# A change to a kernel

A Trainium2 kernel in Tile. Each change is traced through the code before it is run; then its result is given, and at the end why.

## The inputs

From the reference program:

~~~python
kernel_name = 'mk_adj_resnorm_d2_adj_512_8be6e3'
def setup_inputs(seed: int = 0):
    np.random.seed(seed)
    _w = jnp.asarray
    def _rec_inputs():
        import jax
        import jax.numpy as jnp
        _gk = jax.random.key(seed)
        x = -0.001547 + 1.001 * jax.random.normal(jax.random.fold_in(_gk, 1), (128, 128, 512), jnp.float32)
        _w = (1.0 + jnp.arange(128, dtype=jnp.float32)) ** -0.5
        _w = _w / _w.mean()
        _pij = jnp.clip(0.125 * _w[:, None] * _w[None, :], 0.0, 1.0)
        _a = jax.random.uniform(jax.random.fold_in(_gk, 2), (128, 128)) < _pij
        _a = jnp.logical_or(_a, jnp.swapaxes(_a, -1, -2))
        _a = jnp.logical_or(_a, jnp.eye(128, dtype=bool))
        _af = _a.astype(jnp.float32)
        _af = _af * jax.random.uniform(jax.random.fold_in(_gk, 3), (128, 128), jnp.float32, 0.05, 0.237401)
        adj = _af
        return x, adj
    x, adj = _rec_inputs()
    def _L0_gnn_setup():
        import jax, jax.numpy as jnp
        import numpy as np
        key = jax.random.key(seed)
        k1, k2, k3, k4 = jax.random.split(key, 4)
        B, D, N = (4, 128, 512)
        scale = 1.0 / np.sqrt(2 * D)
        x = jax.random.normal(k1, (B, D, N), dtype=jnp.float32)
        W1 = jax.random.normal(k2, (D, D), dtype=jnp.float32) * scale
        W2 = jax.random.normal(k3, (D, D), dtype=jnp.float32) * scale
        b = jax.random.normal(k4, (D,), dtype=jnp.float32) * scale
        return {'x': x, 'W1': W1, 'W2': W2, 'b': b}
    _L0_gnn_all = _L0_gnn_setup()
    _L0_gnn_in = {k: v for k, v in _L0_gnn_all.items() if k in ('b', )}
    del _L0_gnn_all
    def _L1_gnn_setup():
        import jax, jax.numpy as jnp
        import numpy as np
        B, N, D, H = (16, 1025, 512, 8)
        LN_EPS = 1e-05
        def _make_mask(key, n):
            n_proto = n - 1
            adj = jax.random.bernoulli(key, 0.03, (n_proto, n_proto)).astype(jnp.float32)
            adj = jnp.clip(adj + adj.T + jnp.eye(n_proto, dtype=jnp.float32), 0.0, 1.0)
            mask = jnp.zeros((n, n), dtype=jnp.float32)
            mask = mask.at[0, :].set(1.0).at[:, 0].set(1.0)
            mask = mask.at[1:, 1:].set(adj)
            return mask
        key = jax.random.key(seed)
        ks = jax.random.split(key, 7)
        s = 1.0 / np.sqrt(D)
        return {'x': jax.random.normal(ks[0], (B, N, D), dtype=jnp.float32), 'w_qkv': jax.random.uniform(ks[1], (D, 3 * D), dtype=jnp.float32, minval=-s, maxval=s), 'w_proj': jax.random.uniform(ks[2], (D, D), dtype=jnp.float32, minval=-s, maxval=s), 'b_proj': jnp.zeros((D,), dtype=jnp.float32), 'ln_gamma': jnp.ones((D,), dtype=jnp.float32), 'ln_beta': jnp.zeros((D,), dtype=jnp.float32), 'attn_mask': _make_mask(ks[3], N)}
    _L1_gnn_all = _L1_gnn_setup()
    _L1_gnn_in = {k: v for k, v in _L1_gnn_all.items() if k in ('w_qkv', 'w_proj', 'b_proj', 'ln_gamma', 'ln_beta', )}
    del _L1_gnn_all
    return {
        "x": x,
        "adj": adj,
        "L0_gnn_b": _L0_gnn_in["b"],
        "L1_gnn_w_qkv": _L1_gnn_in["w_qkv"],
        "L1_gnn_w_proj": _L1_gnn_in["w_proj"],
        "L1_gnn_b_proj": _L1_gnn_in["b_proj"],
        "L1_gnn_ln_gamma": _L1_gnn_in["ln_gamma"],
        "L1_gnn_ln_beta": _L1_gnn_in["ln_beta"],
    }
~~~

## The kernel

This version passes the check below.

~~~python
from contextlib import ExitStack
import concourse.bass as bass
import concourse.tile as tile
from concourse import mybir
from concourse.bass import ds, ts
from concourse.masks import make_identity
from concourse._compat import with_exitstack
F32 = mybir.dt.float32
AF = mybir.ActivationFunctionType
ALU = mybir.AluOpType
AX = mybir.AxisListType
@with_exitstack
def kernel_body(
    ctx: ExitStack,
    tc: tile.TileContext,
    x: bass.AP,
    adj: bass.AP,
    l0_b: bass.AP,
    w_qkv: bass.AP,
    w_proj: bass.AP,
    b_proj: bass.AP,
    ln_gamma: bass.AP,
    ln_beta: bass.AP,
    out: bass.AP,
):
    nc = tc.nc
    B, P, D = x.shape
    H = 8
    HD = D // H
    KC = D // P
    G = 4
    GT = G * P
    HT = GT // 2
    HE = D // 2
    NG = B // G
    NP = H // 2
    Q = 4
    QS = P // Q
    LA = 10
    EPS = 1e-5
    SCALE = HD ** -0.5
    const = ctx.enter_context(tc.tile_pool(name="const", bufs=1))
    sb = ctx.enter_context(tc.tile_pool(name="sb", bufs=1))
    small = ctx.enter_context(tc.tile_pool(name="small", bufs=4))
    dram = ctx.enter_context(tc.tile_pool(name="dram", bufs=3, space=bass.MemoryType.DRAM))
    psum = ctx.enter_context(tc.tile_pool(name="psum", bufs=1, space=bass.MemoryType.PSUM))
    pin = tc.keep_in_program_order
    def pe(*args, **kwargs):
        pin(nc.tensor.matmul(*args, **kwargs))
    def tt(eng, dst, a, b, op):
        pin(eng.tensor_tensor(dst, a, b, op))
    adj_sb = const.tile([P, P], F32, name="adj_sb")
    pin(nc.sync.dma_start(out=adj_sb, in_=adj))
    bias0 = const.tile([P, 1], F32, name="bias0")
    pin(nc.sync.dma_start(out=bias0, in_=l0_b.unsqueeze(1)))
    def broadcast(queue, name, src):
        t = const.tile([P, D], F32, name=name)
        pin(queue.dma_start(out=t, in_=src.partition_broadcast(P)))
        return t
    xs, pairs = {}, {}
    def load(q, *queues):
        tag, bufs = ("o", 3) if 2 <= q <= 4 else ("x", 2)
        pairs[q] = t = sb.tile([P, 2, D], F32, tag=tag, name=f"x_{q}", bufs=bufs)
        for j, queue in enumerate(queues):
            pin(queue.dma_start(out=t[:, j], in_=x[2 * q + j]))
        if not queues:
            pin(nc.sync.dma_start(out=t, in_=x[ds(2 * q, 2)].rearrange("j p d -> p j d")))
        for j in range(2):
            xs[2 * q + j] = t[:, j]
    def weight_load(w, src, col1, col2, cols, width):
        rows = src.rearrange("(d c p) e -> d p c e", d=2, p=P)
        for i, d, col in ((0, 0, col1), (3, 0, col2), (1, 1, col1), (2, 1, col2)):
            pin(
                nc.sync.dma_start(
                    out=w[:, i, :, ds(cols, width)], in_=rows[d, :, :, ds(col + cols, width)]
                )
            )
    def weight_sums(w, cols, width):
        t = w[:, :, :, ds(cols, width)]
        b11, b21, b22, b12 = (t[:, i] for i in range(4))
        tt(nc.gpsimd, t[:, 4], b12, b11, ALU.subtract)
        tt(nc.gpsimd, t[:, 6], b22, b12, ALU.subtract)
        tt(nc.gpsimd, t[:, 5], b22, t[:, 4], ALU.subtract)
        tt(nc.gpsimd, t[:, 3], b21, t[:, 5], ALU.subtract)
    WQK = [P, 7, 2, D]
    wqk = sb.tile(WQK, F32, tag="wqk", name="wqk")
    wv = const.tile([P, 7, 2, HE], F32, name="wv")
    wp = const.tile([P, 7, 2, HE], F32, name="wp")
    for q in range(2):
        load(q, nc.scalar, nc.sync)
    be_bc = broadcast(nc.scalar, "be_bc", ln_beta)
    weight_load(wqk, w_qkv, 0, D, 0, HE)
    load(2)
    weight_load(wqk, w_qkv, 0, D, HE, HE)
    load(3)
    ident = const.tile([P, P], F32, name="ident")
    make_identity(nc, ident)
    mhalf = const.tile([P, 1], F32, name="mhalf")
    pin(nc.gpsimd.memset(mhalf, -0.5))
    ones = const.tile([1, P], F32, name="ones")
    pin(nc.gpsimd.memset(ones, 1.0))
    adjT = const.tile([P, P], F32, name="adjT")
    pt0 = psum.tile([P, P], F32, tag="po", name="pt0")
    pin(nc.tensor.transpose(pt0, adj_sb, ident))
    pin(nc.vector.tensor_copy(adjT, pt0))
    mask = const.tile([P, P], F32, name="mask")
    pin(nc.vector.tensor_scalar(mask, adj_sb, 0.0, -3.0e38, ALU.is_equal, ALU.mult))
    class Unit:
        def __init__(self, name, lefts, mm, out):
            self.name, self.lefts, self.mm, self.out = name, lefts, mm, out
            self.banks, self.snaps = {}, {}
        def product(self, i):
            bank, first = {1: (1, True), 6: (1, False), 7: (1, False), 2: (2, True),
                           5: (3, True), 3: (3, False), 4: (4, True)}[i]
            if first:
                self.banks[bank] = psum.tile(
                    [P, 2, HT], F32, tag=f"b{bank}", name=f"b{bank}_{self.name}"
                )
            self.mm(self.banks[bank], i - 1, self.lefts[i], first)
        def snap(self, k):
            t = sb.tile([P, 2, HT], F32, tag=f"u{k}", name=f"u{k}_{self.name}")
            pin(nc.scalar.copy(t, self.banks[1]))
            self.snaps[k] = t
        def result(self, half, col):
            bank, k = {(0, 0): (2, 1), (0, 1): (3, 2), (1, 0): (4, 3), (1, 1): (3, 3)}[half, col]
            pin(
                nc.vector.tensor_tensor(
                    self.out[half, col], self.banks[bank], self.snaps[k], ALU.add
                )
            )
    def left_sums(name, a11, a12, a21, a22):
        s = [
            sb.tile([P, 2, HT], F32, tag=f"{name[0]}s{k}", name=f"s{k}_{name}") for k in range(1, 5)
        ]
        return dict(zip((1, 2, 3, 4, 5, 6, 7), (a11, a12, s[3], a22, s[0], s[1], s[2]))), (
            (s[0], a21, a22, ALU.add),
            (s[1], s[0], a11, ALU.subtract),
            (s[2], a11, a21, ALU.subtract),
            (s[3], a12, s[1], ALU.subtract),
        )
    def run_sums(sums, eng=None):
        for dst, a, b, op in sums:
            tt(eng or nc.gpsimd, dst, a, b, op)
    def weight_stationary(w, cols):
        def mm(bank, i, left, first):
            for k in range(2):
                for c in range(2):
                    pe(
                        bank[:, k],
                        lhsT=w[:, i, c, ds(cols + k * P, P)],
                        rhs=left[:, c],
                        start=first and k == 0 and c == 0,
                        stop=True,
                        skip_group_check=True,
                    )
        return mm
    def tokens_stationary(w):
        def mm(bank, i, left, first):
            for k in range(2):
                for c in range(2):
                    pe(
                        bank[:, k],
                        lhsT=left[:, c, ts(k, P)],
                        rhs=w[:, i, c],
                        start=first and k == 0 and c == 0,
                        stop=True,
                        skip_group_check=True,
                    )
        return mm
    NC = 6
    stat_of = {}
    def bn(src, mv, k):
        st = small.tile([P, 6], F32, tag="st", name=f"st_{k}_{mv.name}")
        pin(nc.vector.bn_stats(st, src))
        pin(nc.vector.bn_aggr(mv[:, k], st))
    def finish_stats(mv, keys):
        n = len(keys)
        if n == 0:
            return
        sh = small.tile([P, NC], F32, tag="sh", name=f"sh_{mv.name}")
        pin(nc.vector.tensor_scalar(sh[:, :n], mv[:, :n, 0], -1.0, None, ALU.mult))
        rs = small.tile([P, NC], F32, tag="rs", name=f"rs_{mv.name}")
        pin(nc.gpsimd.tensor_scalar(rs[:, :n], mv[:, :n, 1], EPS, None, ALU.add))
        tt(nc.gpsimd, rs[:, :n], rs[:, :n], mhalf.to_broadcast([P, n]), ALU.pow)
        tt(nc.gpsimd, sh[:, :n], sh[:, :n], rs[:, :n], ALU.mult)
        for k, key in enumerate(keys):
            stat_of[key] = rs[:, k : k + 1], sh[:, k : k + 1]
    def normalize(dst, src, key):
        rs, sh = stat_of.pop(key)
        pin(nc.scalar.activation(dst, src, AF.Identity, bias=sh, scale=rs))
    pas, rr, xts, x1T, spill = {}, {}, {}, {}, {}
    def l0_mm(f, tag="pa"):
        pas[f] = psum.tile([P, D], F32, tag=tag, name=f"pa_{f}")
        pe(pas[f], lhsT=adjT, rhs=xs[f], start=True, stop=True)
    def l0_max(f):
        amax = small.tile([P, 1], F32, tag="amax", name=f"amax_{f}")
        pin(nc.vector.tensor_reduce(amax, pas.pop(f), AX.X, ALU.max))
        rr[f] = small.tile([P, 1], F32, tag="r", name=f"r_{f}")
        pin(nc.vector.tensor_scalar(rr[f], amax, bias0, 0.0, ALU.add, ALU.max))
    def l0_add(f):
        pin(nc.scalar.activation(xs[f], xs[f], AF.Identity, bias=rr.pop(f)))
    def l0_norm(f):
        normalize(xs[f], xs[f], ("y", f))
    def x1T_tile(g):
        if g not in x1T:
            x1T[g] = sb.tile([P, 2, KC, 2, Q, QS], F32, tag="x1T", name=f"x1T_{g}", bufs=2)
        return x1T[g]
    def l0_transpose(q):
        xts[q] = sb.tile([P, Q, KC, 2, QS], F32, tag="xt", name=f"xt_{q}", bufs=2)
        for j in range(2):
            pin(
                nc.vector.transpose(
                    xts[q][:, :, :, j].rearrange("p q c b -> p c q b"),
                    xs[2 * q + j].rearrange("p (c q a) -> p c q a", c=KC, q=Q),
                )
            )
    def l0_transpose_pe(f):
        g, h, j = place(f)
        ps = psum.tile([P, KC, P], F32, tag=f"pss{j % 2}", name=f"pt_{f}")
        for c in range(KC):
            pin(nc.tensor.transpose(ps[:, c], xs[f][:, ts(c, P)], ident))
        pin(
            nc.vector.tensor_copy(x1T_tile(g)[:, h, :, j].rearrange("p c i b -> p c (i b)"), ps)
        )
    def l0_move(q, parts):
        g, h = divmod(q, 2)
        t = x1T_tile(g)[:, h].rearrange("p c j i b -> p (c j) i b")
        for k in parts:
            i, r = divmod(k, Q)
            pin(
                nc.sync.dma_start(
                    out=t[ds(r * QS, QS), :, i],
                    in_=xts[q][ds(i * QS, QS), r].rearrange("p c j b -> p (c j) b"),
                )
            )
    def l0_beta(q):
        t = pairs[q]
        tt(nc.gpsimd, t, t, be_bc.unsqueeze(1).to_broadcast([P, 2, D]), ALU.add)
    def l0_spill(q):
        spill[q] = dram.tile([P, 2, D], F32, tag="spill", name=f"spill_{q}", bufs=14)
        pin(nc.sync.dma_start(out=spill[q], in_=pairs.pop(q)))
    x_lefts, qk, vs = {}, {}, {}
    def x_sums(g):
        t = x1T[g].rearrange("p h c j i b -> p h c (j i b)")
        blocks = [t[:, h, ds(2 * d, 2)] for h in range(2) for d in range(2)]
        x_lefts[g], sums = left_sums(f"x_{g}", *blocks)
        return sums
    def qk_unit(g, q):
        for h in range(2):
            qk[g, q, h] = sb.tile(
                [P, 2, 2, HT], F32, tag=f"qk{h}", name=f"qk_{g}_{q}_{h}", bufs=2 + h
            )
        out = {(h, c): qk[g, q, h][:, c] for h in range(2) for c in range(2)}
        return Unit(f"qk_{g}_{q}", x_lefts[g], weight_stationary(wqk, 2 * q * P), out)
    def v_unit(g):
        for h in range(2):
            vs[g, h] = sb.tile([P, 2, D], F32, tag="v", name=f"v_{g}_{h}", bufs=2)
        out = {(h, c): vs[g, h][:, :, ds(c * HE, HE)] for h in range(2) for c in range(2)}
        return Unit(f"v_{g}", x_lefts.pop(g), tokens_stationary(wv), out)
    pss, prob, psums, pT, pos, oT = {}, {}, {}, {}, {}, {}
    nmax = {}
    def place(b):
        g, j = divmod(b, G)
        return g, j // 2, j % 2
    def scores(b, banks=("pss0", "pss1")):
        g, h, jj = place(b)
        pss[b] = [
            psum.tile([P, NP, P], F32, tag=tag, name=f"pss{par}_{b}")
            for par, tag in enumerate(banks)
        ]
        for pr in range(NP):
            for par in range(2):
                t = qk[g, pr // 2, h][ds(par * HD, HD), :, pr % 2, ts(jj, P)]
                pe(pss[b][par][:, pr], lhsT=t[:, 0], rhs=t[:, 1], start=True, stop=True)
    def softmax_max(b):
        s = sb.tile([P, 2, NP, P], F32, tag="s", name=f"s_{b}", bufs=2)
        for par in range(2):
            pin(
                nc.vector.scalar_tensor_tensor(
                    s[:, par],
                    pss[b][par],
                    SCALE,
                    mask.unsqueeze(1).to_broadcast([P, NP, P]),
                    ALU.mult,
                    ALU.add,
                )
            )
        del pss[b]
        prob[b] = s.rearrange("p a h m -> p (a h) m")
        nmax[b] = small.tile([P, H], F32, tag="nmax", name=f"nmax_{b}")
        pin(nc.vector.tensor_reduce(nmax[b], prob[b], AX.X, ALU.max, negate=True))
    def softmax_exp(b, heads=range(H)):
        if 0 in heads:
            psums[b] = small.tile([P, H], F32, tag="sums", name=f"sums_{b}")
        for i in heads:
            pin(
                nc.scalar.activation(
                    prob[b][:, i],
                    prob[b][:, i],
                    AF.Exp,
                    bias=nmax[b][:, i : i + 1],
                    accum_out=psums[b][:, i : i + 1],
                )
            )
    def softmax_div(b):
        rec = small.tile([P, H], F32, tag="rec", name=f"rec_{b}")
        pin(nc.vector.reciprocal(rec, psums.pop(b)))
        p = prob[b]
        tt(nc.vector, p, p, rec.unsqueeze(2).to_broadcast([P, H, P]), ALU.mult)
    us, hops = {}, {}
    def prob_transpose(b):
        us[b] = u = sb.tile([P, Q, H, QS], F32, tag="pu", name=f"pu_{b}", bufs=2)
        pin(
            nc.vector.transpose(
                u.rearrange("p q h b -> p h q b"),
                prob.pop(b).rearrange("p h (q a) -> p h q a", q=Q),
            )
        )
    def prob_write(b):
        hops[b] = dram.tile([Q, QS, Q, H * QS], F32, tag="hop", name=f"hop_{b}")
        pin(
            nc.sync.dma_start(
                out=hops[b].rearrange("i a q f -> (i a) (q f)"),
                in_=us.pop(b).rearrange("p q h b -> p (q h b)"),
            )
        )
    def prob_read(b):
        hop = hops.pop(b)
        pT[b] = sb.tile([P, Q, H, QS], F32, tag="pT", name=f"pT_{b}", bufs=2)
        for q in range(Q):
            pin(
                nc.sync.dma_start(
                    out=pT[b][ds(q * QS, QS)].rearrange("a i h b -> a i (h b)"),
                    in_=hop[:, :, q].rearrange("i a f -> a i f"),
                )
            )
    def prob_move(b):
        prob_transpose(b)
        prob_write(b)
        prob_read(b)
    def attend(b, tag="po"):
        g, h, jj = place(b)
        v, t = vs[g, h], pT.pop(b)
        pos[b] = psum.tile([P, NP, P], F32, tag=tag, name=f"po_{b}")
        for pr in range(NP):
            for par in range(2):
                pe(
                    pos[b][ds(par * HD, HD), pr],
                    lhsT=v[:, jj, ds((2 * pr + par) * HD, HD)],
                    rhs=t[:, :, par * NP + pr],
                    start=True,
                    stop=True,
                )
    def attend_copy(b):
        g, h, jj = place(b)
        if jj == 0:
            oT[g, h] = sb.tile([P, KC, HT], F32, tag="oT", name=f"oT_{g}_{h}", bufs=2)
        pin(nc.scalar.copy(oT[g, h][:, :, ts(jj, P)], pos.pop(b)))
    o_lefts, os_ = {}, {}
    def o_sums(g):
        blocks = [oT[g, h][:, ds(2 * d, 2)] for h in range(2) for d in range(2)]
        o_lefts[g], sums = left_sums(f"o_{g}", *blocks)
        return sums
    def o_unit(g):
        for h in range(2):
            os_[g, h] = sb.tile([P, 2, D], F32, tag="o", name=f"o_{g}_{h}", bufs=3)
        out = {(h, c): os_[g, h][:, :, ds(c * HE, HE)] for h in range(2) for c in range(2)}
        return Unit(f"o_{g}", o_lefts[g], tokens_stationary(wp), out)
    def last_load():
        t = sb.tile(WQK, F32, tag="wqk", name="wlast")
        w = t[:, :2].rearrange("p a b e -> p (a b) e")
        pin(nc.sync.dma_start(out=w, in_=w_proj.rearrange("(c p) e -> p c e", p=P)))
        return w, t[:, 2:].rearrange("p a b e -> p (a b) e")
    def add_bias(dst, cols):
        pe(dst, lhsT=ones, rhs=bp_bc[0:1, cols], start=False, stop=True, skip_group_check=True)
    def last_project(b, w, tag):
        g, h, jj = place(b)
        ps = psum.tile([P, D], F32, tag=tag, name=f"pp_{b}")
        for c in range(KC):
            pe(
                ps,
                lhsT=oT[g, h][:, c, ts(jj, P)],
                rhs=w[:, c],
                start=c == 0,
                stop=True,
                skip_group_check=True,
            )
        add_bias(ps, slice(0, D))
        os_[b] = ps
    zs, xr = {}, {}
    def o_of(b):
        g, h, jj = place(b)
        return os_[b] if b in os_ else os_[g, h][:, jj]
    def tail_bias(q):
        g, h = divmod(q, 2)
        t = os_[g, h]
        tt(nc.gpsimd, t, t, bp_bc.unsqueeze(1).to_broadcast([P, 2, D]), ALU.add)
    def tail_reload(q):
        xr[q] = sb.tile([P, 2, D], F32, tag="xr", name=f"xr_{q}", bufs=2)
        pin(nc.sync.dma_start(out=xr[q], in_=spill.pop(q)))
        for j in range(2):
            rs_[2 * q + j] = xr[q][:, j]
    def tail_reload_one(b, place):
        rs_[b] = place
        pin(nc.sync.dma_start(out=place, in_=spill[b // 2][:, b % 2]))
    rs_, zp = {}, {}
    def tail_inner(q):
        zp[q] = sb.tile([P, 2, D], F32, tag="z", name=f"z_{q}")
        for j in range(2):
            b = 2 * q + j
            normalize(zp[q][:, j], o_of(b), ("o", b))
            zs[b] = rs_[b]
    def tail_residual(q):
        z, r, (g, h) = zp.pop(q), xr.pop(q), divmod(q, 2)
        rs_pair[q] = r
        tt(nc.gpsimd, z, z, ga_bc.unsqueeze(1).to_broadcast([P, 2, D]), ALU.mult)
        tt(nc.gpsimd, z, z, os_[g, h], ALU.add)
        tt(nc.gpsimd, r, r, z, ALU.add)
    def tail_outer(q):
        for b in (2 * q, 2 * q + 1):
            normalize(zs[b], zs[b], ("z", b))
    def tail_store(q):
        pair = rs_pair.pop(q)
        pin(nc.sync.dma_start(out=out[ds(2 * q, 2)].rearrange("j p d -> p j d"), in_=pair))
    rs_pair, ends = {}, {}
    class Rows:
        def __getitem__(self, b):
            return o_of(b)
    o_rows = Rows()
    def z_tile(b):
        q, j = divmod(b, 2)
        tag, bufs = {58: ("x", 2), 59: ("x", 2), 60: ("z", 1), 61: ("xt", 2)}.get(q, ("xs", 1))
        if tag == "xs":
            zs[b] = sb.tile([P, D], F32, tag=f"xs{b - B + G + 1}", name=f"z_{b}")
            return
        if q not in ends:
            ends[q] = sb.tile([P, 2, D], F32, tag=tag, name=f"zl_{q}", bufs=bufs)
        zs[b] = ends[q][:, j]
    def tail_inner_one(b):
        z_tile(b)
        normalize(zs[b], o_of(b), ("o", b))
    def tail_residual_one(b):
        tt(nc.gpsimd, zs[b], zs[b], ga_bc, ALU.mult)
        tt(nc.gpsimd, zs[b], zs[b], o_of(b), ALU.add)
        tt(nc.gpsimd, zs[b], zs[b], rs_.pop(b), ALU.add)
    def tail_fused(b, mean):
        z_tile(b)
        z, o, (rs, _) = zs[b], o_of(b), stat_of.pop(("o", b))
        stt = nc.vector.scalar_tensor_tensor
        pin(stt(z, o, mean, ga_bc, ALU.subtract, ALU.mult))
        pin(stt(z, z, rs, o, ALU.mult, ALU.add))
        tt(nc.vector, z, z, rs_.pop(b), ALU.add)
    def tail_outer_one(b):
        z = zs.pop(b)
        normalize(z, z, ("z", b))
        pin(nc.sync.dma_start(out=out[b], in_=z))
    def stats(name, *items):
        mv = small.tile([P, NC, 2], F32, tag="mv", name=f"mv_{name}")
        for k, (kind, b) in enumerate(items):
            bn({"o": o_of, "z": zs.get, "y": xs.get}[kind](b), mv, k)
        finish_stats(mv, items)
        return mv
    for f, tag in enumerate(("pa", "po", "b3", "b4")):
        l0_mm(f, tag)
    mv = [small.tile([P, NC, 2], F32, tag="mv", name=f"mv_first_{k}") for k in range(2)]
    for f in range(G):
        l0_max(f)
        l0_add(f)
        if f > 0:
            bn(xs[f - 1], mv[(f - 1) // 2], (f - 1) % 2)
        if f == 2:
            finish_stats(mv[0], [("y", 0), ("y", 1)])
    bn(xs[3], mv[1], 1)
    finish_stats(mv[1], [("y", 2), ("y", 3)])
    weight_sums(wqk, 0, HE)
    weight_sums(wqk, HE, HE)
    for f in range(G):
        l0_norm(f)
    for f in range(G):
        l0_transpose_pe(f)
    sums = x_sums(0)
    cur = qk_unit(0, 0)
    load(4)
    weight_load(wv, w_qkv, 2 * D, 2 * D + HE, 0, HE)
    cur.product(1)
    cur.snap(1)
    cur.product(2)
    run_sums(sums, nc.vector)
    for q in range(2):
        l0_beta(q)
        l0_spill(q)
    cur.result(0, 0)
    cur.product(6)
    cur.snap(2)
    cur.product(5)
    for f, tag in zip(range(G, 2 * G), ("pa", "po", "pss0", "pss1")):
        l0_mm(f, tag)
    for f in range(G, 2 * G):
        l0_max(f)
        l0_add(f)
    cur.product(4)
    cur.product(7)
    stats("second", *(("y", f) for f in range(G, 2 * G)))
    before = cur
    cur = qk_unit(0, 1)
    load(5)
    weight_load(wp, w_proj, 0, HE, 0, HE)
    ga_bc = broadcast(nc.sync, "ga_bc", ln_gamma)
    bp_bc = broadcast(nc.sync, "bp_bc", b_proj)
    weight_sums(wv, 0, HE)
    before.snap(3)
    before.result(1, 1)
    before.result(1, 0)
    for f in range(G, G + 2):
        l0_norm(f)
    cur.product(1)
    cur.snap(1)
    cur.product(2)
    cur.result(0, 0)
    before.product(3)
    before.result(0, 1)
    for f in range(G + 2, 2 * G):
        l0_norm(f)
    cur.product(6)
    cur.snap(2)
    cur.product(5)
    for q in range(2, 4):
        l0_transpose(q)
    for q in range(2, 4):
        l0_beta(q)
        l0_move(q, range(Q * Q))
    for f, tag in ((8, "pa"), (9, "po")):
        l0_mm(f, tag)
        l0_max(f)
        l0_add(f)
    for q in range(2, 4):
        l0_spill(q)
    cur.product(4)
    cur.product(7)
    stats("third", ("y", 8), ("y", 9))
    before = cur
    def tails(p):
        return [q if q >= 0 else None for q in (p - 3, p - 4, p - 5)]
    for p in range(B // 2 - 3):
        g, ph = divmod(p, 2)
        a, b = 2 * p, 2 * p + 1
        first = v_unit(0) if p == 0 else qk_unit(g + 1, ph)
        n = p + 4 if p + 4 < B // 2 else None
        f = p + 5 if p + 5 < B // 2 else None
        ta, tb, to = tails(p)
        mv = small.tile([P, NC, 2], F32, tag="mv", name=f"mv_{p}")
        keys = []
        def one(kind, src, q):
            for t in (2 * q, 2 * q + 1):
                bn(src[t], mv, len(keys))
                keys.append((kind, t))
        if p > 0:
            attend(a - 2)
            before.snap(3)
            attend_copy(a - 2)
            attend(b - 2, "pa")
            attend_copy(b - 2)
            scores(a)
            scores(b, ("po", "pa"))
        else:
            before.snap(3)
        before.result(1, 1)
        if ph == 0 and p > 0:
            run_sums(xsums[2:3])
        if ph == 0 and ta is not None:
            tail_bias(ta)
        if ph == 0 and g > 0:
            run_sums(o_sums(g - 1))
        if n is not None:
            for j in range(2):
                l0_norm(2 * n + j)
        if tb is not None:
            tail_inner(tb)
            tail_residual(tb)
        if p > 0:
            softmax_max(a)
        before.result(1, 0)
        if p > 0:
            softmax_max(b)
        first.product(1)
        first.snap(1)
        first.product(2)
        if p > 0:
            softmax_exp(a)
        first.result(0, 0)
        before.product(3)
        before.result(0, 1)
        if p == 0:
            scores(a)
            scores(b, ("po", "pa"))
            softmax_max(a)
            softmax_max(b)
            softmax_exp(a)
        if ph == 0 and p > 0:
            run_sums(xsums[3:])
        if n is not None:
            l0_transpose(n)
            l0_move(n, range(8))
            l0_beta(n)
        if ph == 1 and ta is not None:
            tail_bias(ta)
        first.product(6)
        softmax_exp(b, range(4))
        first.snap(2)
        softmax_exp(b, range(4, H))
        first.product(5)
        first.product(4)
        first.product(7)
        softmax_div(a)
        prob_transpose(a)
        prob_write(a)
        if n is not None:
            l0_move(n, range(8, 11))
        prob_read(a)
        if ph == 1 and tb is not None:
            one("z", zs, tb)
        if ph == 0 and ta is not None:
            one("o", o_rows, ta)
        first.snap(3)
        softmax_div(b)
        prob_transpose(b)
        prob_write(b)
        if n is not None:
            l0_move(n, range(11, 14))
        prob_read(b)
        first.result(1, 1)
        first.result(1, 0)
        if f is not None:
            for j in range(2):
                l0_mm(2 * f + j, f"pss{j}")
        if to is not None:
            tail_outer(to)
            tail_store(to)
        if n is not None:
            l0_move(n, range(14, 16))
            l0_spill(n)
        if ta is not None:
            tail_reload(ta)
        if p + 6 < B // 2:
            load(p + 6)
        if p == 0:
            weight_sums(wp, 0, HE)
            xsums = x_sums(1)
            run_sums(xsums[:3])
            second = qk_unit(1, 0)
        else:
            second = v_unit(g + 1) if ph else o_unit(g - 1)
        second.product(1)
        second.snap(1)
        second.product(2)
        if f is not None:
            for j in range(2):
                l0_max(2 * f + j)
                l0_add(2 * f + j)
        if ph == 0 and tb is not None:
            one("z", zs, tb)
        if ph == 1 and ta is not None:
            one("o", o_rows, ta)
        first.product(3)
        first.result(0, 1)
        second.product(6)
        second.snap(2)
        second.product(5)
        second.result(0, 0)
        second.product(4)
        second.product(7)
        if p == 0:
            run_sums(xsums[3:])
        if f is not None:
            one("y", xs, f)
        finish_stats(mv, keys)
        if ph == 1 and g + 2 < NG:
            xsums = x_sums(g + 2)
            run_sums(xsums[:2])
        before = second
    L = B - 1
    p = B // 2 - 3
    a, b = 2 * p, 2 * p + 1
    first = qk_unit(NG - 1, 1)
    attend(a - 2)
    before.snap(3)
    attend_copy(a - 2)
    attend(b - 2, "pa")
    attend_copy(b - 2)
    scores(a)
    scores(b, ("po", "pa"))
    before.result(1, 1)
    tail_inner(p - 4)
    tail_residual(p - 4)
    softmax_max(a)
    before.result(1, 0)
    softmax_max(b)
    first.product(1)
    first.snap(1)
    first.product(2)
    softmax_exp(a)
    first.result(0, 0)
    before.product(3)
    before.result(0, 1)
    first.product(6)
    softmax_exp(b, range(4))
    first.snap(2)
    softmax_exp(b, range(4, H))
    first.product(5)
    first.product(4)
    first.product(7)
    for q in (p - 3, p - 2):
        tail_bias(q)
    softmax_div(a)
    prob_move(a)
    mv = small.tile([P, NC, 2], F32, tag="mv", name="mv_last")
    bn(zs[2 * p - 8], mv, 0)
    bn(zs[2 * p - 7], mv, 1)
    first.snap(3)
    softmax_div(b)
    prob_move(b)
    first.result(1, 1)
    first.result(1, 0)
    tail_outer(p - 5)
    tail_store(p - 5)
    tail_reload(p - 3)
    second = v_unit(NG - 1)
    second.product(1)
    second.snap(1)
    second.product(2)
    for k in range(4):
        bn(o_of(2 * p - 6 + k), mv, 2 + k)
    finish_stats(mv, [("z", 2 * p - 8), ("z", 2 * p - 7)] + [("o", 2 * p - 6 + k) for k in range(4)])
    first.product(3)
    first.result(0, 1)
    scores(L - 3)
    softmax_max(L - 3)
    second.product(6)
    second.snap(2)
    second.product(5)
    softmax_exp(L - 3)
    second.result(0, 0)
    second.product(4)
    second.product(7)
    wlast, room = last_load()
    for t in (L - 9, L - 8):
        tail_reload_one(t, room[:, t - L + 9])
    before = second
    attend(L - 5)
    before.snap(3)
    attend_copy(L - 5)
    attend(L - 4, "pa")
    attend_copy(L - 4)
    sums = o_sums(NG - 2)
    cur = o_unit(NG - 2)
    scores(L - 2)
    before.result(1, 1)
    run_sums(sums)
    tail_outer(p - 4)
    for t in (L - 11, L - 10):
        tail_inner_one(t)
        tail_residual_one(t)
    softmax_max(L - 2)
    before.result(1, 0)
    cur.product(1)
    cur.snap(1)
    cur.product(2)
    for k in range(2):
        add_bias(cur.banks[2][:, k], slice(0, HE))
    before.product(3)
    for t in (L - 9, L - 8):
        tail_inner_one(t)
    softmax_div(L - 3)
    prob_move(L - 3)
    softmax_exp(L - 2)
    tail_store(p - 4)
    for t in range(L - 7, L + 1):
        tail_reload_one(t, room[:, t - L + 9])
    cur.result(0, 0)
    before.result(0, 1)
    scores(L - 1)
    cur.product(4)
    for k in range(2):
        add_bias(cur.banks[4][:, k], slice(0, HE))
    cur.product(6)
    cur.snap(2)
    cur.product(5)
    for k in range(2):
        add_bias(cur.banks[3][:, k], slice(HE, D))
    cur.product(7)
    for t in (L - 9, L - 8):
        tail_residual_one(t)
    softmax_div(L - 2)
    prob_move(L - 2)
    softmax_max(L - 1)
    attend(L - 3)
    attend_copy(L - 3)
    last_project(L - 3, wlast, "b2")
    scores(L)
    mv = small.tile([P, NC, 2], F32, tag="mv", name="mv_last_1")
    bn(zs[L - 11], mv, 0)
    softmax_max(L)
    softmax_exp(L - 1)
    bn(zs[L - 10], mv, 1)
    finish_stats(mv, [("z", L - 11), ("z", L - 10)])
    cur.snap(3)
    attend(L - 2, "pa")
    attend_copy(L - 2)
    last_project(L - 2, wlast, "b1")
    softmax_exp(L)
    softmax_div(L - 1)
    prob_move(L - 1)
    cur.result(1, 1)
    cur.result(1, 0)
    cur.product(3)
    stats("last_2", ("o", L - 5), ("o", L - 4))
    for t in (L - 11, L - 10):
        tail_outer_one(t)
    for t in (L - 5, L - 4):
        tail_inner_one(t)
        tail_residual_one(t)
    softmax_div(L)
    prob_move(L)
    cur.result(0, 1)
    attend(L - 1)
    attend_copy(L - 1)
    last_project(L - 1, wlast, "b4")
    mv3 = stats("last_3", ("o", L - 3), ("o", L - 2), ("o", L - 7), ("o", L - 6))
    stats("last_4", ("z", L - 9), ("z", L - 8))
    for t in (L - 7, L - 6):
        tail_inner_one(t)
        tail_residual_one(t)
    for t in (L - 9, L - 8):
        tail_outer_one(t)
    tail_fused(L - 3, mv3[:, 0, 0:1])
    tail_fused(L - 2, mv3[:, 1, 0:1])
    attend(L, "pa")
    attend_copy(L)
    last_project(L, wlast, "b3")
    mv5 = stats("last_5", ("o", L - 1), ("z", L - 3), ("z", L - 2))
    mv6 = stats("last_6", ("o", L), ("z", L - 5), ("z", L - 4))
    tail_fused(L - 1, mv5[:, 0, 0:1])
    for t in (L - 3, L - 2):
        tail_outer_one(t)
    tail_fused(L, mv6[:, 0, 0:1])
    for t in (L - 5, L - 4):
        tail_outer_one(t)
    stats("last_7", ("z", L - 1), ("z", L - 7), ("z", L - 6))
    stats("last_8", ("z", L))
    for t in (L - 1, L - 7, L - 6, L):
        tail_outer_one(t)
_INS = [
    "x",
    "adj",
    "L0_gnn_b",
    "L1_gnn_w_qkv",
    "L1_gnn_w_proj",
    "L1_gnn_b_proj",
    "L1_gnn_ln_gamma",
    "L1_gnn_ln_beta",
]
_OUTS = [((128, 128, 512), "float32")]
def kernel(**inputs):
    import numpy as _np
    import concourse.bacc as _bacc
    import concourse.tile as _tile
    from concourse import mybir as _mybir
    from concourse.bass_utils import run_bass_kernel_spmd as _run
    nc = _bacc.Bacc("TRN2", target_bir_lowering=False, num_devices=1)
    arrays, args = {}, []
    for name in _INS:
        a = _np.ascontiguousarray(inputs[name])
        arrays[f"in_{name}_dram"] = a
        args.append(
            nc.dram_tensor(
                f"in_{name}_dram", a.shape, _mybir.dt.from_np(a.dtype), kind="ExternalInput"
            ).ap()
        )
    for i, (shape, dtype) in enumerate(_OUTS):
        dt = _mybir.dt.from_np(_np.dtype(dtype))
        args.append(nc.dram_tensor(f"out_{i}_dram", shape, dt, kind="ExternalOutput").ap())
    with _tile.TileContext(nc) as tc:
        kernel_body(tc, *args)
    r = _run(nc, [arrays], core_ids=[0])
    got = tuple(r.results[0][f"out_{i}_dram"] for i in range(len(_OUTS)))
    return got[0]
~~~

## The check

Each version is built for the chip and then run in the instruction-level simulator with its race detector on. The run must end, and the outputs must be finite and agree with the reference within bounds. A version can fail by a data race, a semaphore race, a deadlock, NaN or inf, wrong values, a read of memory that it has not written, or a refusal by the build. The simulator fills memory that was never written with NaN and refuses most reads of bytes that still belong to an earlier tile. Tile gives a tile its slot at its first write; tiles of one tag take their slots in the order in which the code first writes them, while other ready work may be reordered; a deadlock over slots is found when the kernel is built.

## Change 1, to the kernel above

~~~diff
--- before.py
+++ after.py
@@ -188,7 +188,7 @@
     def normalize(dst, src, key):
         rs, sh = stat_of.pop(key)
         pin(nc.scalar.activation(dst, src, AF.Identity, bias=sh, scale=rs))
-    pas, rr, xts, x1T, spill = {}, {}, {}, {}, {}
+    pas, rr, xts, xhops, x1T, spill = {}, {}, {}, {}, {}, {}
     def l0_mm(f, tag="pa"):
         pas[f] = psum.tile([P, D], F32, tag=tag, name=f"pa_{f}")
         pe(pas[f], lhsT=adjT, rhs=xs[f], start=True, stop=True)
@@ -222,15 +222,22 @@
         pin(
             nc.vector.tensor_copy(x1T_tile(g)[:, h, :, j].rearrange("p c i b -> p c (i b)"), ps)
         )
-    def l0_move(q, parts):
+    def l0_write(q):
+        xhops[q] = dram.tile([Q, QS, Q, KC * 2 * QS], F32, tag="xhop", name=f"xhop_{q}")
+        pin(
+            nc.sync.dma_start(
+                out=xhops[q].rearrange("i a q f -> (i a) (q f)"),
+                in_=xts.pop(q).rearrange("p q c j b -> p (q c j b)"),
+            )
+        )
+    def l0_read(q):
         g, h = divmod(q, 2)
-        t = x1T_tile(g)[:, h].rearrange("p c j i b -> p (c j) i b")
-        for k in parts:
-            i, r = divmod(k, Q)
+        hop = xhops.pop(q)
+        for r in range(Q):
             pin(
                 nc.sync.dma_start(
-                    out=t[ds(r * QS, QS), :, i],
-                    in_=xts[q][ds(i * QS, QS), r].rearrange("p c j b -> p (c j) b"),
+                    out=x1T_tile(g)[ds(r * QS, QS), h].rearrange("a c j i b -> a i (c j) b"),
+                    in_=hop[:, :, r].rearrange("i a (c b) -> a i c b", b=QS),
                 )
             )
     def l0_beta(q):
@@ -363,7 +370,8 @@
         return sums
     def o_unit(g):
         for h in range(2):
-            os_[g, h] = sb.tile([P, 2, D], F32, tag="o", name=f"o_{g}_{h}", bufs=3)
+            tag, bufs = ("x", 2) if g == NG - 2 else ("o", 3)
+            os_[g, h] = sb.tile([P, 2, D], F32, tag=tag, name=f"o_{g}_{h}", bufs=bufs)
         out = {(h, c): os_[g, h][:, :, ds(c * HE, HE)] for h in range(2) for c in range(2)}
         return Unit(f"o_{g}", o_lefts[g], tokens_stationary(wp), out)
     def last_load():
@@ -429,7 +437,7 @@
     o_rows = Rows()
     def z_tile(b):
         q, j = divmod(b, 2)
-        tag, bufs = {58: ("x", 2), 59: ("x", 2), 60: ("z", 1), 61: ("xt", 2)}.get(q, ("xs", 1))
+        tag, bufs = {58: ("xt", 2), 59: ("xt", 2), 60: ("z", 1), 61: ("qk0", 2)}.get(q, ("xs", 1))
         if tag == "xs":
             zs[b] = sb.tile([P, D], F32, tag=f"xs{b - B + G + 1}", name=f"z_{b}")
             return
@@ -476,7 +484,7 @@
     weight_sums(wqk, HE, HE)
     for f in range(G):
         l0_norm(f)
-    for f in range(G):
+    for f in range(2):
         l0_transpose_pe(f)
     sums = x_sums(0)
     cur = qk_unit(0, 0)
@@ -484,6 +492,8 @@
     weight_load(wv, w_qkv, 2 * D, 2 * D + HE, 0, HE)
     cur.product(1)
     cur.snap(1)
+    for f in range(2, G):
+        l0_transpose_pe(f)
     cur.product(2)
     run_sums(sums, nc.vector)
     for q in range(2):
@@ -513,9 +523,9 @@
     before.result(1, 0)
     for f in range(G, G + 2):
         l0_norm(f)
+    cur.product(2)
     cur.product(1)
     cur.snap(1)
-    cur.product(2)
     cur.result(0, 0)
     before.product(3)
     before.result(0, 1)
@@ -526,9 +536,10 @@
     cur.product(5)
     for q in range(2, 4):
         l0_transpose(q)
+        l0_write(q)
+        l0_beta(q)
     for q in range(2, 4):
-        l0_beta(q)
-        l0_move(q, range(Q * Q))
+        l0_read(q)
     for f, tag in ((8, "pa"), (9, "po")):
         l0_mm(f, tag)
         l0_max(f)
@@ -541,7 +552,8 @@
     before = cur
     def tails(p):
         return [q if q >= 0 else None for q in (p - 3, p - 4, p - 5)]
-    for p in range(B // 2 - 3):
+    LAST = B // 2 - 4
+    for p in range(LAST + 1):
         g, ph = divmod(p, 2)
         a, b = 2 * p, 2 * p + 1
         first = v_unit(0) if p == 0 else qk_unit(g + 1, ph)
@@ -570,64 +582,68 @@
         if ph == 0 and ta is not None:
             tail_bias(ta)
         if ph == 0 and g > 0:
-            run_sums(o_sums(g - 1))
+            sums = o_sums(g - 1)
+            run_sums(sums[:3])
         if n is not None:
             for j in range(2):
                 l0_norm(2 * n + j)
         if tb is not None:
             tail_inner(tb)
-            tail_residual(tb)
         if p > 0:
             softmax_max(a)
         before.result(1, 0)
         if p > 0:
             softmax_max(b)
-        first.product(1)
-        first.snap(1)
-        first.product(2)
-        if p > 0:
+            first.product(1)
+            first.snap(1)
+            first.product(2)
             softmax_exp(a)
+        else:
+            first.product(2)
+            first.product(1)
+            first.snap(1)
         first.result(0, 0)
         before.product(3)
         before.result(0, 1)
+        if ph == 0 and p > 0:
+            run_sums(xsums[3:])
+        if ph == 0 and g > 0:
+            run_sums(sums[3:])
+        if tb is not None:
+            tail_residual(tb)
+        if n is not None:
+            l0_transpose(n)
+            l0_write(n)
+            l0_beta(n)
+        if ph == 1 and ta is not None:
+            tail_bias(ta)
+        first.product(6)
         if p == 0:
+            first.snap(2)
             scores(a)
             scores(b, ("po", "pa"))
             softmax_max(a)
             softmax_max(b)
             softmax_exp(a)
-        if ph == 0 and p > 0:
-            run_sums(xsums[3:])
-        if n is not None:
-            l0_transpose(n)
-            l0_move(n, range(8))
-            l0_beta(n)
-        if ph == 1 and ta is not None:
-            tail_bias(ta)
-        first.product(6)
-        softmax_exp(b, range(4))
-        first.snap(2)
-        softmax_exp(b, range(4, H))
+            softmax_exp(b)
+        else:
+            softmax_exp(b, range(4))
+            first.snap(2)
+            softmax_exp(b, range(4, H))
         first.product(5)
         first.product(4)
         first.product(7)
+        if n is not None:
+            l0_read(n)
         softmax_div(a)
-        prob_transpose(a)
-        prob_write(a)
-        if n is not None:
-            l0_move(n, range(8, 11))
-        prob_read(a)
+        prob_move(a)
         if ph == 1 and tb is not None:
             one("z", zs, tb)
         if ph == 0 and ta is not None:
             one("o", o_rows, ta)
         first.snap(3)
         softmax_div(b)
-        prob_transpose(b)
-        prob_write(b)
-        if n is not None:
-            l0_move(n, range(11, 14))
-        prob_read(b)
+        prob_move(b)
         first.result(1, 1)
         first.result(1, 0)
         if f is not None:
@@ -637,32 +653,32 @@
             tail_outer(to)
             tail_store(to)
         if n is not None:
-            l0_move(n, range(14, 16))
             l0_spill(n)
         if ta is not None:
             tail_reload(ta)
         if p + 6 < B // 2:
             load(p + 6)
         if p == 0:
-            weight_sums(wp, 0, HE)
             xsums = x_sums(1)
             run_sums(xsums[:3])
             second = qk_unit(1, 0)
+        elif p == LAST:
+            second = qk_unit(g + 1, 1)
         else:
             second = v_unit(g + 1) if ph else o_unit(g - 1)
-        second.product(1)
+        for i in (1, 2) if f is not None else (2, 1):
+            second.product(i)
         second.snap(1)
-        second.product(2)
         if f is not None:
             for j in range(2):
                 l0_max(2 * f + j)
                 l0_add(2 * f + j)
+        first.product(3)
+        first.result(0, 1)
         if ph == 0 and tb is not None:
             one("z", zs, tb)
         if ph == 1 and ta is not None:
             one("o", o_rows, ta)
-        first.product(3)
-        first.result(0, 1)
         second.product(6)
         second.snap(2)
         second.product(5)
@@ -671,6 +687,8 @@
         second.product(7)
         if p == 0:
             run_sums(xsums[3:])
+        if p == 1:
+            weight_sums(wp, 0, HE)
         if f is not None:
             one("y", xs, f)
         finish_stats(mv, keys)
@@ -679,171 +697,157 @@
             run_sums(xsums[:2])
         before = second
     L = B - 1
-    p = B // 2 - 3
-    a, b = 2 * p, 2 * p + 1
-    first = qk_unit(NG - 1, 1)
-    attend(a - 2)
+    po_pa = ("po", "pa")
+    def biased(unit, i):
+        unit.product(i)
+        bank, cols = {2: (2, slice(0, HE)), 5: (3, slice(HE, D)), 4: (4, slice(0, HE))}[i]
+        for k in range(2):
+            add_bias(unit.banks[bank][:, k], cols)
+    before, o_u, v_u = second, o_unit(NG - 3), v_unit(NG - 1)
+    attend(L - 7)
     before.snap(3)
-    attend_copy(a - 2)
-    attend(b - 2, "pa")
-    attend_copy(b - 2)
-    scores(a)
-    scores(b, ("po", "pa"))
+    attend_copy(L - 7)
+    attend(L - 6, "pa")
+    attend_copy(L - 6)
+    scores(L - 5)
+    scores(L - 4, po_pa)
     before.result(1, 1)
-    tail_inner(p - 4)
-    tail_residual(p - 4)
-    softmax_max(a)
+    tail_inner(B // 2 - 7)
+    softmax_max(L - 5)
     before.result(1, 0)
-    softmax_max(b)
-    first.product(1)
-    first.snap(1)
-    first.product(2)
-    softmax_exp(a)
-    first.result(0, 0)
+    softmax_max(L - 4)
+    o_u.product(1)
+    o_u.snap(1)
+    biased(o_u, 2)
+    softmax_exp(L - 5)
+    o_u.result(0, 0)
     before.product(3)
     before.result(0, 1)
-    first.product(6)
-    softmax_exp(b, range(4))
-    first.snap(2)
-    softmax_exp(b, range(4, H))
-    first.product(5)
-    first.product(4)
-    first.product(7)
-    for q in (p - 3, p - 2):
-        tail_bias(q)
-    softmax_div(a)
-    prob_move(a)
-    mv = small.tile([P, NC, 2], F32, tag="mv", name="mv_last")
-    bn(zs[2 * p - 8], mv, 0)
-    bn(zs[2 * p - 7], mv, 1)
-    first.snap(3)
-    softmax_div(b)
-    prob_move(b)
-    first.result(1, 1)
-    first.result(1, 0)
-    tail_outer(p - 5)
-    tail_store(p - 5)
-    tail_reload(p - 3)
-    second = v_unit(NG - 1)
-    second.product(1)
-    second.snap(1)
-    second.product(2)
-    for k in range(4):
-        bn(o_of(2 * p - 6 + k), mv, 2 + k)
-    finish_stats(mv, [("z", 2 * p - 8), ("z", 2 * p - 7)] + [("o", 2 * p - 6 + k) for k in range(4)])
-    first.product(3)
-    first.result(0, 1)
+    tail_residual(B // 2 - 7)
+    o_u.product(6)
     scores(L - 3)
+    softmax_exp(L - 4, range(4))
+    o_u.snap(2)
+    softmax_exp(L - 4, range(4, H))
+    softmax_div(L - 5)
+    prob_move(L - 5)
+    biased(o_u, 5)
     softmax_max(L - 3)
-    second.product(6)
-    second.snap(2)
-    second.product(5)
-    softmax_exp(L - 3)
-    second.result(0, 0)
-    second.product(4)
-    second.product(7)
+    scores(L - 2, po_pa)
+    biased(o_u, 4)
+    o_u.product(7)
+    softmax_exp(L - 3, range(4))
+    o_u.snap(3)
+    softmax_exp(L - 3, range(4, H))
+    softmax_div(L - 4)
+    prob_move(L - 4)
+    softmax_max(L - 2)
+    o_u.result(1, 1)
+    o_u.result(1, 0)
+    tail_reload(B // 2 - 6)
     wlast, room = last_load()
-    for t in (L - 9, L - 8):
+    for t in range(L - 9, L + 1):
         tail_reload_one(t, room[:, t - L + 9])
-    before = second
+    v_u.product(2)
+    v_u.product(1)
+    v_u.snap(1)
+    o_u.product(3)
+    softmax_exp(L - 2, range(4))
+    o_u.result(0, 1)
+    v_u.result(0, 0)
+    v_u.product(6)
+    v_u.snap(2)
+    softmax_exp(L - 2, range(4, H))
+    v_u.product(5)
+    v_u.product(4)
+    v_u.product(7)
+    softmax_div(L - 3)
+    prob_transpose(L - 3)
+    prob_write(L - 3)
+    stats(
+        "last_1",
+        ("z", L - 13), ("z", L - 12), ("o", L - 11), ("o", L - 10), ("o", L - 9), ("o", L - 8),
+    )
     attend(L - 5)
-    before.snap(3)
+    v_u.snap(3)
     attend_copy(L - 5)
     attend(L - 4, "pa")
     attend_copy(L - 4)
-    sums = o_sums(NG - 2)
-    cur = o_unit(NG - 2)
-    scores(L - 2)
-    before.result(1, 1)
-    run_sums(sums)
-    tail_outer(p - 4)
-    for t in (L - 11, L - 10):
+    prob_read(L - 3)
+    scores(L - 1)
+    v_u.result(1, 1)
+    for t in range(L - 11, L - 7):
         tail_inner_one(t)
-        tail_residual_one(t)
-    softmax_max(L - 2)
-    before.result(1, 0)
-    cur.product(1)
-    cur.snap(1)
-    cur.product(2)
-    for k in range(2):
-        add_bias(cur.banks[2][:, k], slice(0, HE))
-    before.product(3)
-    for t in (L - 9, L - 8):
-        tail_inner_one(t)
-    softmax_div(L - 3)
-    prob_move(L - 3)
-    softmax_exp(L - 2)
-    tail_store(p - 4)
-    for t in range(L - 7, L + 1):
-        tail_reload_one(t, room[:, t - L + 9])
-    cur.result(0, 0)
-    before.result(0, 1)
-    scores(L - 1)
-    cur.product(4)
-    for k in range(2):
-        add_bias(cur.banks[4][:, k], slice(0, HE))
-    cur.product(6)
-    cur.snap(2)
-    cur.product(5)
-    for k in range(2):
-        add_bias(cur.banks[3][:, k], slice(HE, D))
-    cur.product(7)
-    for t in (L - 9, L - 8):
-        tail_residual_one(t)
+    tail_residual_one(L - 11)
+    softmax_max(L - 1)
+    scores(L, po_pa)
+    v_u.result(1, 0)
+    run_sums(o_sums(NG - 2))
+    o_u = o_unit(NG - 2)
+    o_u.product(1)
+    o_u.snap(1)
+    biased(o_u, 2)
     softmax_div(L - 2)
     prob_move(L - 2)
-    softmax_max(L - 1)
+    softmax_exp(L - 1)
+    softmax_max(L)
+    o_u.result(0, 0)
+    v_u.product(3)
+    v_u.result(0, 1)
+    for t in range(L - 10, L - 7):
+        tail_residual_one(t)
+    o_u.product(6)
+    softmax_exp(L, range(4))
+    o_u.snap(2)
+    softmax_exp(L, range(4, H))
+    biased(o_u, 5)
+    biased(o_u, 4)
+    o_u.product(7)
+    softmax_div(L - 1)
+    prob_move(L - 1)
     attend(L - 3)
+    o_u.snap(3)
     attend_copy(L - 3)
-    last_project(L - 3, wlast, "b2")
-    scores(L)
-    mv = small.tile([P, NC, 2], F32, tag="mv", name="mv_last_1")
-    bn(zs[L - 11], mv, 0)
-    softmax_max(L)
-    softmax_exp(L - 1)
-    bn(zs[L - 10], mv, 1)
-    finish_stats(mv, [("z", L - 11), ("z", L - 10)])
-    cur.snap(3)
     attend(L - 2, "pa")
     attend_copy(L - 2)
-    last_project(L - 2, wlast, "b1")
-    softmax_exp(L)
-    softmax_div(L - 1)
-    prob_move(L - 1)
-    cur.result(1, 1)
-    cur.result(1, 0)
-    cur.product(3)
-    stats("last_2", ("o", L - 5), ("o", L - 4))
-    for t in (L - 11, L - 10):
-        tail_outer_one(t)
+    tail_outer(B // 2 - 7)
+    tail_store(B // 2 - 7)
+    o_u.result(1, 1)
+    softmax_div(L)
+    prob_move(L)
+    o_u.result(1, 0)
+    o_u.product(3)
+    o_u.result(0, 1)
+    stats("last_2", ("o", L - 5), ("o", L - 4), ("z", L - 11), ("z", L - 10))
+    last_project(L - 3, wlast, "b2")
+    last_project(L - 2, wlast, "pss0")
     for t in (L - 5, L - 4):
         tail_inner_one(t)
         tail_residual_one(t)
-    softmax_div(L)
-    prob_move(L)
-    cur.result(0, 1)
     attend(L - 1)
     attend_copy(L - 1)
-    last_project(L - 1, wlast, "b4")
-    mv3 = stats("last_3", ("o", L - 3), ("o", L - 2), ("o", L - 7), ("o", L - 6))
-    stats("last_4", ("z", L - 9), ("z", L - 8))
+    for t in (L - 11, L - 10):
+        tail_outer_one(t)
+    last_project(L - 1, wlast, "pss1")
+    stats("last_3", ("z", L - 9), ("z", L - 8), ("o", L - 7), ("o", L - 6))
+    mv = stats("last_4", ("o", L - 3), ("o", L - 2))
     for t in (L - 7, L - 6):
         tail_inner_one(t)
         tail_residual_one(t)
+    attend(L, "pa")
+    attend_copy(L)
+    last_project(L, wlast, "b1")
     for t in (L - 9, L - 8):
         tail_outer_one(t)
-    tail_fused(L - 3, mv3[:, 0, 0:1])
-    tail_fused(L - 2, mv3[:, 1, 0:1])
-    attend(L, "pa")
-    attend_copy(L)
-    last_project(L, wlast, "b3")
-    mv5 = stats("last_5", ("o", L - 1), ("z", L - 3), ("z", L - 2))
-    mv6 = stats("last_6", ("o", L), ("z", L - 5), ("z", L - 4))
-    tail_fused(L - 1, mv5[:, 0, 0:1])
+    tail_fused(L - 3, mv[:, 0, 0:1])
+    tail_fused(L - 2, mv[:, 1, 0:1])
+    mv = stats("last_5", ("o", L - 1), ("z", L - 5), ("z", L - 4))
+    mv2 = stats("last_6", ("o", L), ("z", L - 3), ("z", L - 2))
+    tail_fused(L - 1, mv[:, 0, 0:1])
+    for t in (L - 5, L - 4):
+        tail_outer_one(t)
+    tail_fused(L, mv2[:, 0, 0:1])
     for t in (L - 3, L - 2):
-        tail_outer_one(t)
-    tail_fused(L, mv6[:, 0, 0:1])
-    for t in (L - 5, L - 4):
         tail_outer_one(t)
     stats("last_7", ("z", L - 1), ("z", L - 7), ("z", L - 6))
     stats("last_8", ("z", L))
~~~

### Trace

1. Hunks in order.
 - `xhops` dictionary added.
 - `l0_move` becomes `l0_write` (SBUF `xt` to a DRAM tile, tag `xhop`) and `l0_read` (four DMAs into `x1T`).
 - `o_unit(NG - 2)` takes tag `x` (2 slots) in place of `o` (3).
 - `z_tile`: pairs 58 and 59 move to `xt`, and 61 to `qk0`.
 - Prologue: PE transposes of rows 2 and 3 come after `snap(1)`; product 2 precedes product 1 in the second qk unit; `l0_write`/`l0_read` are used.
 - Loop: `LAST = 60`, the same 61 trips; sums split 3+1; `tail_residual` later; trip 0 reordered; at p = 60 `second` is `qk_unit(g + 1, 1)`, not `o_unit(29)`; `weight_sums(wp...)` moves to p = 1.
 - Tail rewritten: `o_unit(NG - 3)` and `v_unit(NG - 1)` run after the loop, with biases added on PE and different PSUM tags for the last projections.

2. Hop through DRAM. `l0_write(q)` writes `xhops[q]` as partition (i a), free (q c j b). `l0_read` takes `hop[:, :, r]`, indexed i, a, (c j b), and writes partitions r*32+a, dims i, (c j), b. The old move sent source partition i*32+a, block r, to partition r*32+a, column block i. These are the same mapping. Both sides have shape [32, 4, 8, 32], and c (step 256) and j (step 128) merge in `x1T`. Dim 0 is the partition, as the Trainium skill's SBUF page requires. The write and the reads are linked by tile dependencies. For q = 2, 3 at most two hops are live. In the loop one write and its read share a trip. This closes.

3. Prologue transposes. Product 1 reads a11, which is h = 0 of `x1T[0]`, filled by f = 0 and 1. Product 2 reads a12, also h = 0. Rows 2 and 3 are h = 1, transposed before product 2 and before `run_sums(sums, nc.vector)`, the first reader of a21 and a22. This closes.

4. Product 2 before product 1. Product 2 opens tag `b2`; its previous holder was read by `result(0, 0)`, issued earlier. Product 1 opens `b1`, last read by `snap(3)`, issued earlier. Each is `first=True` in its own bank, so no accumulation group is cut. This closes.

5. `weight_sums(wp, 0, HE)` at the end of p = 1. The first reader is `o_unit(0)`, the `second` of p = 2. The weight load is in the prologue. This closes.

6. Tag sizes. `xt` is Q*KC*2*QS = 1024 floats and `qk0` is 2*2*256 = 1024 floats, equal to the [P, 2, 512] z tiles. `x` is [P, 2, 512] as well. No growth in SBUF.

7. Loop trips. At p = 0, `first` is v(0) and `second` is qk(1, 0). At p = 2 (g = 1, ph = 0), `first` is qk(2, 0) and `second` is o(0), all of whose products but 3 are issued inside that trip. At p = 58 (g = 29) `second` is o(28). At p = 59 it is v(30). At p = 60 (g = 30, ph = 0) `first` is qk(31, 0) and `second` is now qk(31, 1). `o_sums(29)` has been built and its four sums run, but no product of o(29) is issued inside the loop. It is constructed after it: `o_u = o_unit(NG - 3)` with NG = 32.

8. What do o(29)'s products read? `o_sums` passes `blocks = [oT[g, h][:, ds(2 * d, 2)] ...]` and `left_sums` maps product 1 to a11, 2 to a12 and 4 to a22 directly. So product 1 and product 2 read `oT[29, 0]`, and product 4 reads `oT[29, 1]`. The sums alone do not free these tiles.

9. How many `oT` slots are there, and who takes them? `oT[g, h] = sb.tile(..., tag="oT", ..., bufs=2)`, created when `jj == 0`. In trip 60, a = 120, so attends 118 and 119 run; place(118) is g = 29, h = 1, jj = 0, giving `oT[29, 1]`. At that point both slots hold `oT[29, 0]` and `oT[29, 1]`. After the loop, L = 127 and `attend_copy(L - 7)` is row 120: divmod(120, 4) = (30, 0), so h = 0 and jj = 0. A new tile `oT[30, 0]` is first written there. It needs the slot of `oT[29, 0]`, whose last readers are `o_u.product(1)` and `o_u.product(2)`.

10. Can those products run first? PE order is pinned through `pin(nc.tensor.matmul(...))`. The post-loop order on PE is `attend(L - 7)`, `attend(L - 6, "pa")`, `scores(L - 5)`, `scores(L - 4, po_pa)`, then `o_u.product(1)`. `attend(L - 7)` writes tag `po`, and the PSUM pool has `bufs=1`. `scores(L - 4, po_pa)` opens a new tile of tag `po`, so it must wait for `attend_copy(L - 7)` to read the old one. Its `pa` half also waits for `attend_copy(L - 6)`, which writes the second half of the same `oT[30, 0]`.

11. The cycle: `attend_copy(L - 7)` waits for the slot of `oT[29, 0]`; that waits for `o_u.product(1)` and `(2)`; these stand on PE behind `scores(L - 4, po_pa)`; that waits for `po`, released by `attend_copy(L - 7)`. Could it be loosened by a third `oT` slot? The diff leaves `bufs=2`. Could reordering help? The matmuls and the scalar copies are pinned, and tiles of `po` are first written in code order. Before the change o(29) was the `second` of trip 60, so products 1, 2 and 4 preceded `attend(a - 2)` of row 120 and no cycle existed.

12. Second `oT` changeover: o(30)'s products 1, 2 and 4 are issued before `attend_copy(L - 3)`, which opens `oT[31, 0]`. That place is sound; only the o(29) place is wrong.

13. Other tail places. `x_lefts[31]` serves qk(31, 0), qk(31, 1) and then v(31), which pops it last. `last_load` takes `wqk` after both qk units of group 31. Biases: `biased` adds columns 0 to 255 to banks 2 and 4 and 256 to 511 to bank 3. Results (0,0) and (1,0) use banks 2 and 4 and write column half 0, while (0,1) and (1,1) use bank 3 and write half 1. Bank 3 holds the bias from `biased(o_u, 5)` before `result(1, 1)` and keeps it when product 3 is added. This closes.

14. Weighing. The slot cycle of step 11 does not depend on timing: every link is a pinned order or a single-slot wait. It is met when the tile slots are scheduled, before any simulation. No operand in the earlier hunks showed an illegal form. The forecast is a deadlock over the `oT` slots and the `po` bank, found by the build.

Verdict before the run: it deadlocks (chance of passing: 6 in 100).

### Result

The version deadlocked.

~~~text
DeadlockException: Deadlock detected!
Tile qk_31_1_1_15846 (needed by I-15944, InstTensorTensor from kernel.py::127) is waiting for a slot of tag 'qk1' of pool 'sb' (bufs=3); all of that tag's slots are held by qk_30_0_1_15187, qk_30_1_1_15444, qk_31_0_1_15676.
Tile oT_30_0_15912 (needed by I-15913, InstTensorCopy from kernel.py::365) is waiting for a slot of tag 'oT' of pool 'sb' (bufs=2); all of that tag's slots are held by oT_29_0_15457, oT_29_1_15689.
Tile pss0_123_15934 (needed by I-15936, InstMatmult from kernel.py::49) is waiting for a slot of tag 'po' of pool 'psum' (bufs=1); all of that tag's slots are held by po_120_15901.
If the tiles on a line above must be live at the same time, raise bufs= for their tag or give some of them another tag.
  line 886, in kernel: with _tile.TileContext(nc) as tc:
~~~

## Trying a fix

Step 11: `oT_30_0_15912` waits on `oT_29_0_15457`, `pss0_123_15934` on `po_120_15901`; `qk_31_1_1_15846` waits behind those scores. Products 1 and 2 must precede row 120's attend. The rewritten tail also drops `tail_outer(p - 5)` and `tail_store(p - 5)` for pair 56, leaving output rows 112 and 113 unwritten.

~~~diff
--- before.py
+++ after.py
@@ -705,6 +705,9 @@
             add_bias(unit.banks[bank][:, k], cols)
     before, o_u, v_u = second, o_unit(NG - 3), v_unit(NG - 1)
+    before.snap(3)
+    o_u.product(1)
+    o_u.snap(1)
+    biased(o_u, 2)
     attend(L - 7)
-    before.snap(3)
     attend_copy(L - 7)
     attend(L - 6, "pa")
@@ -717,7 +720,4 @@
     before.result(1, 0)
     softmax_max(L - 4)
-    o_u.product(1)
-    o_u.snap(1)
-    biased(o_u, 2)
     softmax_exp(L - 5)
     o_u.result(0, 0)
@@ -745,4 +745,6 @@
     o_u.result(1, 1)
     o_u.result(1, 0)
+    tail_outer(B // 2 - 8)
+    tail_store(B // 2 - 8)
     tail_reload(B // 2 - 6)
     wlast, room = last_load()
~~~

`before.snap(3)` frees `b1`, and the loop's `second.result(0, 0)` already freed `b2` and `u1`, so the moved products can run and free `oT_29_0` before `attend_copy(L - 7)`. No slot is added. Pair 56 has its z statistics from trip 60, and its store precedes the reload that takes its `xr` slot. The later tile handovers recount cleanly; the long tail, never yet simulated, remains the risk. Chance of passing: 88 in 100.

The patched version was refused by the build.

~~~text
ValueError: Unable to balance aps with more than 3 dims for APs x1T_1_369 and xhop_2_360 with shapes [32, 4, 8, 32] and [32, 4, 8, 32]; aps [[2048, 32], [32, 4], [128, 8], [1, 32]] and [[1024, 32], [32768, 4], [32, 8], [1, 32]]
  Generated at kernel.py:238
  line 888, in kernel: with _tile.TileContext(nc) as tc:
~~~

### A second try, on top of the first

The first fault is gone: the deadlock no longer shows, and the build now refuses a DMA which that fault had hidden. In `l0_read`, `x1T_1_369` steps its partition, row block, column block and element by 2048, 32, 128 and 1, while `xhop_2_360` steps them by 1024, 32768, 32 and 1. On the `x1T` side no neighbouring dims merge, so four remain against a limit of 3. The read's two rearranges set this off; the mapping of step 2 is unharmed. A repair must keep it with at most three dims a side. Storing the hop as row, block, column, source block, element makes each read one contiguous run per partition. Each write, split by source block, then merges block with column. Sixteen smaller reads would also do, but need more DMAs.

~~~diff
--- before.py
+++ after.py
@@ -224,11 +224,13 @@
         )
     def l0_write(q):
-        xhops[q] = dram.tile([Q, QS, Q, KC * 2 * QS], F32, tag="xhop", name=f"xhop_{q}")
-        pin(
-            nc.sync.dma_start(
-                out=xhops[q].rearrange("i a q f -> (i a) (q f)"),
-                in_=xts.pop(q).rearrange("p q c j b -> p (q c j b)"),
-            )
-        )
+        xhops[q] = dram.tile([QS, Q, KC * 2, Q, QS], F32, tag="xhop", name=f"xhop_{q}")
+        src = xts.pop(q)
+        for i in range(Q):
+            pin(
+                nc.sync.dma_start(
+                    out=xhops[q][:, :, :, i].rearrange("a q c b -> a (q c) b"),
+                    in_=src[ds(i * QS, QS)].rearrange("a q c j b -> a (q c j) b"),
+                )
+            )
     def l0_read(q):
         g, h = divmod(q, 2)
@@ -237,6 +239,6 @@
             pin(
                 nc.sync.dma_start(
-                    out=x1T_tile(g)[ds(r * QS, QS), h].rearrange("a c j i b -> a i (c j) b"),
-                    in_=hop[:, :, r].rearrange("i a (c b) -> a i c b", b=QS),
+                    out=x1T_tile(g)[ds(r * QS, QS), h].rearrange("a c j i b -> a (c j i b)"),
+                    in_=hop[:, r].rearrange("a c i b -> a (c i b)"),
                 )
             )
~~~

The write becomes [32, 32, 32] on both sides, with hop steps 4096, 128, 1; the read becomes [32, 1024]. Source partition i*32+a, block r still reaches partition r*32+a, column block i. Four writes replace one, the four reads stay, and the hop size is unchanged. The reads depend on all four writes through the tile. The tail's values have still not been simulated, which is the main risk. Chance of passing: 86 in 100.

The patched version passed the check.

The run confirms the patched version, which was not run on a chip; neither the pair-56 store nor the layout change was tested alone. The patch cures the faults and keeps the move of o(29). It gives up the single hop write, now four, and puts o(29)'s first products ahead of row 120's `attend`. The first try's "must precede row 120's attend" is false: preceding `scores(L - 4, po_pa)` on PE would be enough.

## Why change 1 failed

A slot is freed only after its tile's last use (here, for `oT[29, 0]`, its last reader), while pinned order stays fixed; both come from the code and the first message. Before the change, o(29)'s products 1, 2 and 4 were issued in trip 60, before row 120's `attend`.

The second rule comes from the build's refusal: each side of a DMA may have at most three dims once its own neighbouring dims that merge are merged. The old `l0_move` took one source block per DMA and so kept to three.

On a chip. The build stops while the instructions are being ordered, so no program exists and nothing reaches a chip.

The trace in hindsight. The forecast was right. Steps 9 to 11 decided it. Step 14's "a single-slot wait" is false for `oT`, which has two slots, both held. Its "No operand in the earlier hunks showed an illegal form" is false too: the read in `l0_read` needs four dims, and step 2 compared shapes and mapping but not the dims of the DMA. Step 12's "only the o(29) place is wrong" holds for the `oT` changeovers but not for the tail.

Step 13 missed that the loop's last `tail_outer(to)` and `tail_store(to)` take pair 55 and the tail takes `B // 2 - 7`, pair 57. Pair 56 (rows 112 and 113) is therefore never stored in the failing version; no run showed that fault by itself. The first result said nothing of the hop, the biases or the later tail. The patched version passed with its new hop layout, and with the biases and the later tail as the change wrote them but for the place of `biased(o_u, 2)` and the added pair-56 `tail_outer` and `tail_store`.

To carry over. When a unit is moved past a pinned attend and copy, list the tiles its products still read, count their tag's slots, and check whether anything that those products stand behind in the pinned engine order waits in turn for the first write of the next tile of that tag. When a move goes through a new layout, count the dims of each DMA that are left after merging on both sides, besides checking the mapping. When a tail is rewritten, also count which pair each store covers.
